# A change to a kernel

A Trainium2 kernel in Tile for eight cores. Each change is traced through the code before it is run; then its result is given, and at the end why.

## The inputs

From the reference program:

~~~python
kernel_name = 'mk_prb_d1_jaxref_r8_84eb24'
~~~

The reference program's inputs, by name, type and shape, before any split over the cores:

~~~text
L0_attn_hidden_states: bfloat16 [2, 1024, 256]
L0_attn_basis_q: bfloat16 [64, 256]
L0_attn_phase_q: bfloat16 [256, 64]
L0_attn_amp_q: bfloat16 [256, 64]
L0_attn_basis_k: bfloat16 [64, 256]
L0_attn_phase_k: bfloat16 [256, 64]
L0_attn_amp_k: bfloat16 [256, 64]
L0_attn_basis_v: bfloat16 [64, 256]
L0_attn_phase_v: bfloat16 [256, 64]
L0_attn_amp_v: bfloat16 [256, 64]
L0_attn_basis_o: bfloat16 [64, 256]
L0_attn_phase_o: bfloat16 [256, 64]
L0_attn_amp_o: bfloat16 [256, 64]
L0_ffn_w_norm: bfloat16 [256]
L0_ffn_w_router: bfloat16 [256, 32]
L0_ffn_w_gate: bfloat16 [32, 256, 176]
L0_ffn_w_up: bfloat16 [32, 256, 176]
L0_ffn_w_down: bfloat16 [32, 176, 256]
L0_ffn_sw_gate: bfloat16 [256, 704]
L0_ffn_sw_up: bfloat16 [256, 704]
L0_ffn_sw_down: bfloat16 [704, 256]
L0_ffn_w_shared_gate: bfloat16 [256, 1]
~~~

## The kernel

This version passes the check below.

~~~python
import numpy as np
import concourse.bass as bass
import concourse.tile as tile
from concourse import mybir
F32 = mybir.dt.float32
BF = mybir.dt.bfloat16
I32 = mybir.dt.int32
U32 = mybir.dt.uint32
ACT = mybir.ActivationFunctionType
ALU = mybir.AluOpType
AX = mybir.AxisListType
ET = mybir.EngineType
PSUM = bass.MemoryType.PSUM
DRAM = bass.MemoryType.DRAM
MAGIC = 12582912.0
H = 256
MAT = "qkvo"
def input_shard_spec():
    ep = ("core_a", "core_b", "hbm")
    return {
        "L0_ffn_w_gate": (ep, None, None),
        "L0_ffn_w_up": (ep, None, None),
        "L0_ffn_w_down": (ep, None, None),
    }
def _layout(parts):
    offs, n = {}, 0
    for name, w in parts:
        offs[name] = (n, w)
        n += w
    return offs, n
CB, NCB = _layout([("ident", 128), ("nident", 128), ("tris", 128), ("ones", 128), ("iota32", 32), ("iota16", 16), ("iota8", 8), ("tok", 32)])
CF, NCF = _layout([("mE", 64), ("mHi", 128), ("Esel", 4),
                   ("gE", 32), ("krow", 1), ("hm", 2)])
def _consts():
    p = np.arange(128)
    cb = np.zeros((128, NCB), np.float32)
    cf = np.zeros((128, NCF), np.float32)
    def put(a, lay, name, v):
        o, w = lay[name]
        a[:, o:o + w] = v
    put(cb, CB, "ident", np.eye(128))
    put(cb, CB, "nident", -np.eye(128))
    put(cb, CB, "tris", (p[:, None] < p[None, :]).astype(np.float32))
    put(cb, CB, "ones", 1.0)
    put(cb, CB, "iota32", np.arange(32)[None, :])
    put(cb, CB, "iota16", np.arange(16)[None, :])
    put(cb, CB, "iota8", np.arange(8)[None, :])
    cj = np.arange(16)
    put(cb, CB, "tok", np.concatenate([(cj % 2)[None, :] + 2 * p[:, None], (cj // 2 * 256)[None, :] + 0 * p[:, None]], 1))
    e_of, hi_of = p // 16, p % 16
    col = np.arange(64)
    put(cf, CF, "mE", (e_of[:, None] == col[None, :] % 32 // 8).astype(np.float32))
    col = np.arange(128)
    put(cf, CF, "mHi", (hi_of[:, None] == col[None, :] // 8).astype(np.float32))
    put(cf, CF, "Esel", (e_of[:, None] == np.arange(4)[None, :]).astype(np.float32))
    e = np.arange(32)
    put(cf, CF, "gE", (e // 4 * 512 + e % 4)[None, :])
    put(cf, CF, "krow", (p % 32 == 16).astype(np.float32)[:, None])
    put(cf, CF, "hm", 0.25 * (p[:, None] // 32 % 2 == np.arange(2)[None, :]))
    return cb, cf
def kernel(tc, ins, outs):
    nc = tc.nc
    I = {k.replace("L0_ffn_", "").replace("L0_attn_", ""): v for k, v in ins.items()}
    out = outs[0]
    pid = nc.partition_id()
    cb_np, cf_np = _consts()
    import ml_dtypes
    cb_d = nc.inline_tensor(cb_np.astype(ml_dtypes.bfloat16), name="own_cb")
    cf_d = nc.inline_tensor(cf_np, name="own_cf")
    groups = [list(range(8))]
    xflat = I["hidden_states"].rearrange("b s h -> (b s) h")
    with (
        tc.tile_pool(name="w", bufs=1) as wp,
        tc.tile_pool(name="d", bufs=1, space=DRAM) as dp,
        tc.tile_pool(name="psS", bufs=2, space=PSUM) as psS,
        tc.tile_pool(name="psT", bufs=2, space=PSUM) as psT,
        tc.tile_pool(name="psV", bufs=1, space=PSUM) as psV,
        tc.tile_pool(name="psM", bufs=1, space=PSUM) as psM,
        tc.tile_pool(name="work", bufs=2) as wk,
        tc.manual_schedule(engines={ET.PE, ET.DVE, ET.Activation, ET.Pool}),
    ):
        def T(shape, dt, name):
            return wp.tile(shape, dt, name=name)
        xb = T([128, 4, 2, H], BF, "xb")
        ph = T([128, 4, 2, 64], BF, "ph")
        am = T([128, 4, 2, 64], BF, "am")
        bas = T([64, 4, H], BF, "bas")
        cb = T([128, NCB], BF, "cb")
        cf = T([128, NCF], F32, "cf")
        wn = T([128, 2], BF, "wn")
        wr = T([128, 2, 33], BF, "wr")
        swg = T([128, 2, 704], BF, "swg")
        swu = T([128, 2, 704], BF, "swu")
        swd = T([128, 6, H], BF, "swd")
        wg = T([128, 4, 2, 176], BF, "wg")
        wu = T([128, 4, 2, 176], BF, "wu")
        wd = T([88, 4, 2, H], BF, "wd")
        def ld_ph(eng, i):
            eng.dma_start(out=ph[:, i], in_=I[f"phase_{MAT[i]}"].rearrange("(a p) h -> p a h", p=128))
        def ld_am(eng, i):
            eng.dma_start(out=am[:, i], in_=I[f"amp_{MAT[i]}"].rearrange("(a p) h -> p a h", p=128))
        def ld_bas(eng, i):
            eng.dma_start(out=bas[:, i], in_=I[f"basis_{MAT[i]}"][:, :])
        dmy = T([128, 1], F32, "dmy")
        wt = T([64, 2, 16, 32], BF, "wt")
        Va = T([128, 8, 16, 17], BF, "Va")
        Mz = T([128, 2, 4, 2, 128], BF, "Mz")
        mh = T([128, 10], F32, "mh")
        zz = T([128, 512], BF, "zz")
        nc.vector.memset(zz[:], 0.0)
        nc.vector.memset(dmy[:], 0.0)
        nc.vector.memset(mh[:], -0.5)
        nc.vector.memset(wt[:], 0.0)
        nc.vector.memset(Va[:, :, :, 16:17], 1.0)
        nc.vector.memset(Mz[:], 0.0)
        ld_ph(nc.scalar, 1)
        ld_ph(nc.scalar, 0)
        nc.scalar.dma_start(out=cb[:], in_=cb_d[:, :])
        ld_bas(nc.scalar, 1)
        ld_bas(nc.scalar, 0)
        nc.scalar.activation(out=dmy[:], in_=dmy[:], func=ACT.Sin)
        base = (pid // 4) * 1024
        for i in range(4):
            row = base + ((pid + i) % 4) * 256
            nc.sync.dma_start(
                out=xb[:, i], in_=xflat[bass.ds(row, 256), :].rearrange("(p j) h -> p j h", j=2))
        ld_am(nc.gpsimd, 1)
        ld_am(nc.gpsimd, 0)
        nc.gpsimd.dma_start(out=cf[:], in_=cf_d[:, :])
        nc.gpsimd.dma_start(out=wn[:], in_=I["w_norm"].rearrange("(a p) -> p a", p=128))
        nc.gpsimd.dma_start(out=wr[:, :, 0:32], in_=I["w_router"].rearrange("(a p) e -> p a e", p=128))
        nc.gpsimd.dma_start(out=wr[:, :, 32:33], in_=I["w_shared_gate"].rearrange("(a p) e -> p a e", p=128))
        ld_ph(nc.sync, 2)
        ld_ph(nc.sync, 3)
        ld_am(nc.sync, 2)
        ld_am(nc.sync, 3)
        ld_bas(nc.sync, 2)
        ld_bas(nc.sync, 3)
        for e in range(4):
            nc.sync.dma_start(out=wg[:, e], in_=I["w_gate"][e].rearrange("(a p) f -> p a f", p=128))
            nc.sync.dma_start(out=wu[:, e], in_=I["w_up"][e].rearrange("(a p) f -> p a f", p=128))
            nc.sync.dma_start(out=wd[:, e], in_=I["w_down"][e].rearrange("(f p) h -> p f h", p=88))
        nc.sync.dma_start(out=swg[:], in_=I["sw_gate"].rearrange("(a p) f -> p a f", p=128))
        nc.sync.dma_start(out=swu[:], in_=I["sw_up"].rearrange("(a p) f -> p a f", p=128))
        nc.sync.dma_start(out=swd[:, 0:5], in_=I["sw_down"][0:640].rearrange("(a p) h -> p a h", p=128))
        nc.sync.dma_start(out=swd[:64, 5], in_=I["sw_down"][640:704])
        def C(name, n=128):
            lay, t = (CB, cb) if name in CB else (CF, cf)
            o, w = lay[name]
            return t[:n, o:o + w]
        def pM(name):
            return psM.tile([128, 512], F32, tag="M", name=name)
        def pT(name):
            return psT.tile([128, 512], F32, tag="T", name=name)
        def pS(name):
            return psS.tile([128, 1024], F32, tag="S", name=name)
        y = T([128, 512], F32, "y")
        kk = T([128, 512], F32, "kk")
        sn = T([128, 512], F32, "sn")
        W = T([128, 4, 2, 64], BF, "W")
        def cos_a(i2, eng):
            c = slice(i2 * 256, i2 * 256 + 256)
            src = ph[:, 2 * i2:2 * i2 + 2].rearrange("p a b c -> p (a b c)")
            eng.tensor_scalar(out=y[:, c], in0=src, scalar1=float(1 / (2 * np.pi)), scalar2=0.25,
                              op0=ALU.mult, op1=ALU.add)
            eng.tensor_scalar(out=kk[:, c], in0=y[:, c], scalar1=MAGIC, scalar2=-MAGIC, op0=ALU.add, op1=ALU.add)
            eng.tensor_tensor(out=y[:, c], in0=y[:, c], in1=kk[:, c], op=ALU.subtract)
        def cos_s(i2):
            c = slice(i2 * 256, i2 * 256 + 256)
            nc.scalar.activation(out=sn[:, c], in_=y[:, c], func=ACT.Sin, scale=6.283185)
        def exp_table():
            nc.scalar.activation(out=dmy[:], in_=dmy[:], func=ACT.Exp)
        def cos_b(i2, eng):
            c = slice(i2 * 256, i2 * 256 + 256)
            eng.tensor_tensor(out=W[:, 2 * i2:2 * i2 + 2].rearrange("p a b c -> p (a b c)"), in0=sn[:, c],
                              in1=am[:, 2 * i2:2 * i2 + 2].rearrange("p a b c -> p (a b c)"), op=ALU.mult)
        st = T([128, 8, 6], F32, "st")
        mv = T([128, 8, 2], F32, "mv")
        nmr = T([128, 8], F32, "nmr")
        def xstats(i):
            for t in (2 * i, 2 * i + 1):
                nc.vector.bn_stats(out=st[:, t], in_=xb[:, t // 2, t % 2])
            for t in (2 * i, 2 * i + 1):
                nc.vector.bn_aggr(out=mv[:, t], in_=st[:, t])
        vv = T([128, 10], F32, "vv")
        rr_ = T([128, 10], F32, "rr_")
        rstd = rr_[:, 2:10]
        s_own = rr_[:, 0:2]
        def xrstd(i):
            c = slice(2 * i, 2 * i + 2)
            e = slice(2 + 2 * i, 4 + 2 * i)
            nc.vector.tensor_scalar(out=vv[:, e], in0=mv[:, c, 1], scalar1=1e-5, scalar2=None, op0=ALU.add)
            nc.gpsimd.tensor_tensor(out=rr_[:, e], in0=vv[:, e], in1=mh[:, e], op=ALU.pow)
        def x2scale():
            nc.vector.tensor_scalar(out=vv[:, 0:2], in0=mv[:, 0:2, 1], scalar1=1.0 + 1e-6, scalar2=1e-11,
                                    op0=ALU.mult, op1=ALU.add)
            nc.gpsimd.tensor_tensor(out=rr_[:, 0:2], in0=vv[:, 0:2], in1=mh[:, 0:2], op=ALU.pow)
        xn = T([128, 8, H], BF, "xn")
        xnT = T([128, 2, 1024], BF, "xnT")
        def xnorm(i, ts=(0, 1)):
            for t in ts:
                t += 2 * i
                nc.vector.tensor_scalar(out=xn[:, t], in0=xb[:, t // 2, t % 2], scalar1=mv[:, t, 0:1],
                                        scalar2=rstd[:, t:t + 1], op0=ALU.subtract, op1=ALU.mult)
        def xnorm_act(i):
            c = slice(2 * i, 2 * i + 2)
            nc.vector.scalar_tensor_tensor(out=nmr[:, c], in0=mv[:, c, 0], scalar=-1.0, in1=rstd[:, c],
                                           op0=ALU.mult, op1=ALU.mult)
            for t in (2 * i, 2 * i + 1):
                nc.scalar.activation(out=xn[:, t], in_=xb[:, t // 2, t % 2], func=ACT.Identity,
                                     scale=rstd[:, t:t + 1], bias=nmr[:, t:t + 1])
        def xtr(i, eng):
            ps = pT("psx")
            psb = ps[:, 0:256].bitcast(BF).rearrange("p (a t q) -> p a t q", a=2, t=2)
            for a in range(2):
                for t in range(2):
                    nc.tensor.transpose(psb[:, a, t], xn[:, 2 * i + t, a * 128:(a + 1) * 128], C("ident"))
            o = xnT[:, :, i * 256:(i + 1) * 256].rearrange("p a (t q) -> p a t q", t=2)
            if eng == "v":
                nc.vector.tensor_copy(out=o, in_=psb)
            else:
                nc.scalar.copy(o, psb)
        MTg = T([128, 4, 2, 2, 128], BF, "MTg")
        MTvo = T([128, 2, 2, H], BF, "MTvo")
        wt2 = T([64, 2, H], BF, "wt2")
        def w_tr(i2):
            ps = pM("psw")
            psb = ps[:64, 0:256].bitcast(BF)
            for m in range(2):
                for a in range(2):
                    nc.tensor.transpose(psb[:, m * 256 + a * 128:m * 256 + (a + 1) * 128], W[:, 2 * i2 + m, a], C("ident"))
            if i2 == 0:
                nc.scalar.copy(wt[:, :, :, 0:16], psb.rearrange("p (m h d) -> p m h d", m=2, d=16))
            else:
                nc.scalar.copy(wt2[:].rearrange("p m h -> p (m h)"), psb)
        def mt_g(g, ps):
            for m in range(2):
                for a in range(2):
                    c = (2 * m + a) * 128
                    nc.tensor.matmul(ps[:, c:c + 128], lhsT=bas[:, m, a * 128:(a + 1) * 128],
                                     rhs=wt[:, m, 4 * g:4 * g + 4].rearrange("p h d -> p (h d)"), start=True, stop=True)
            nc.scalar.copy(MTg[:, g].rearrange("p m a c -> p (m a c)"), ps[:, 0:512])
        def mt_vo(m, ps):
            for a in range(2):
                nc.tensor.matmul(ps[:, a * 256:(a + 1) * 256], lhsT=bas[:, 2 + m, a * 128:(a + 1) * 128],
                                 rhs=wt2[:, m], start=True, stop=True)
            nc.scalar.copy(MTvo[:, m].rearrange("p a c -> p (a c)"), ps[:, 0:512])
        KT = T([128, 4, 1024], BF, "KT")
        QTm = T([128, 4, 2, 256], BF, "QTm")
        QAm = T([128, 4, 2, 256], BF, "QAm")
        def kproj(g, hf, ps, eng):
            for a in range(2):
                nc.tensor.matmul(ps[:, 0:512], lhsT=MTg[:, g, 1, a], rhs=xnT[:, a, hf * 512:(hf + 1) * 512],
                                 start=(a == 0), stop=(a == 1))
            o = KT[:, g, hf * 512:(hf + 1) * 512]
            if eng == "vs":
                nc.vector.tensor_scalar(out=o[:, 0:256], in0=ps[:, 0:256], scalar1=C("krow"), scalar2=None, op0=ALU.add)
                nc.scalar.activation(out=o[:, 256:512], in_=ps[:, 256:512], func=ACT.Identity, bias=C("krow"))
            elif eng == "v":
                nc.vector.tensor_scalar(out=o, in0=ps[:, 0:512], scalar1=C("krow"), scalar2=None, op0=ALU.add)
            else:
                nc.scalar.activation(out=o, in_=ps[:, 0:512], func=ACT.Identity, bias=C("krow"))
        def qproj(g, ps):
            for a in range(2):
                nc.tensor.matmul(ps[:, 0:256], lhsT=MTg[:, g, 0, a], rhs=xnT[:, a, 0:256], start=(a == 0), stop=(a == 1))
            R["psq"] = ps
            q_ev(g, 0)
            if g > 0:
                q_ev(g, 1)
        def q_ev(g, sl):
            nc.scalar.activation(out=QTm[:, g, sl], in_=R["psq"][:, 0:256], func=ACT.Copy, scale=C("hm")[:, sl:sl + 1])
        def vproj(t2, ps):
            for t in range(2):
                kt = 2 * t2 + t
                for a in range(2):
                    nc.tensor.matmul(ps[:, t * 256:(t + 1) * 256], lhsT=xnT[:, a, kt * 128:(kt + 1) * 128],
                                     rhs=MTvo[:, 0, a], start=(a == 0), stop=(a == 1))
            nc.scalar.copy(Va[:, 2 * t2:2 * t2 + 2, :, 0:16], ps[:, 0:512].rearrange("p (t h d) -> p t h d", t=2, d=16))
        R = {}
        def warm(n):
            if "warm" not in R:
                R["warm"] = psV.tile([128, 512], F32, tag="V", name="warm")
            for _ in range(n):
                nc.tensor.matmul(R["warm"][:], lhsT=zz[:, 0:128], rhs=zz[:], start=True, stop=True)
        def warm_half(i):
            up = head(i)[2]
            r = slice(64 * (1 - up), 64 * (1 - up) + 64)
            ps = pM("wm") if up else R["warm"]
            for _ in range(2):
                nc.tensor.matmul(ps[:], lhsT=zz[r, 0:128], rhs=zz[r], start=True, stop=True)
                yield
        def prologue():
            warm(12)
            cos_a(0, nc.vector)
            cos_s(0)
            xstats(0)
            xrstd(0)
            cos_b(0, nc.vector)
            w_tr(0)
            warm(3)
            xstats(1)
            xrstd(1)
            mt_g(0, pM("psm0"))
            warm(1)
            xnorm(0)
            xtr(0, "s")
            warm(2)
            xstats(2)
            xrstd(2)
            xnorm_act(1)
            rt_xT()
            warm(3)
            xstats(3)
            xrstd(3)
            x2scale()
            rt_pool()
            xtr(1, "s")
            warm(2)
            xnorm(2)
            xnorm(3)
            xtr(2, "v")
            kproj(0, 0, pS("psk"), "s")
            xtr(3, "v")
            qproj(0, pM("psq"))
            cos_a(1, nc.gpsimd)
            warm(1)
            kproj(0, 1, pS("psk"), "vs")
            q_ev(0, 1)
            warm(1)
            rt_mm()
            warm(1)
        xs = T([128, 2, H], BF, "xs")
        xT = T([128, 2, 256], BF, "xT")
        x2T = T([128, 2, 256], BF, "x2T")
        wnf = T([128, 2], F32, "wnf")
        wrf = T([128, 2, 33], F32, "wrf")
        whl = T([128, 2, 2, 33], BF, "whl")
        csum = T([128, 33], F32, "csum")
        nmean = T([128, 2], F32, "nmean")
        lg = T([128, 2, 33], F32, "lg")
        m8 = T([128, 2, 8], F32, "m8")
        i8 = T([128, 2, 8], U32, "i8")
        idxf = T([128, 2, 4], BF, "idxf")
        eq = T([128, 2, 4, 32], BF, "eq")
        mk = T([128, 2, 32], BF, "mk")
        mk2 = T([128, 2, 2, 32], BF, "mk2")
        amask = T([128, 8, 2, 32], BF, "amask")
        def rt_pool():
            nc.gpsimd.tensor_scalar(out=nmean[:], in0=mv[:, 0:2, 0], scalar1=-1.0, scalar2=None, op0=ALU.mult)
            nc.gpsimd.tensor_copy(out=wnf[:], in_=wn[:])
            for a in range(2):
                nc.gpsimd.tensor_scalar(out=wrf[:, a], in0=wr[:, a], scalar1=wnf[:, a:a + 1], scalar2=None, op0=ALU.mult)
            nc.gpsimd.tensor_copy(out=whl[:, 0], in_=wrf[:])
            nc.gpsimd.tensor_tensor(out=whl[:, 1], in0=wrf[:], in1=whl[:, 0], op=ALU.subtract)
        def rt_xT():
            ps = pT("psxT")
            psb = ps[:, 0:256].bitcast(BF).rearrange("p (a t q) -> p a t q", a=2, t=2)
            for a in range(2):
                for t in range(2):
                    nc.tensor.transpose(psb[:, a, t], xb[:, 0, t, a * 128:(a + 1) * 128], C("ident"))
            nc.scalar.copy(xT[:].rearrange("p a (t q) -> p a t q", t=2), psb)
        def rt_mm():
            ps = pT("psr")
            R["ps"] = ps
            k = 0
            for a in range(2):
                for hl in range(2):
                    nc.tensor.matmul(ps[:, 0:33], lhsT=C("ones"), rhs=whl[:, hl, a], start=(k == 0), stop=(k == 3))
                    k += 1
            for j in range(2):
                k = 0
                for a in range(2):
                    for hl in range(2):
                        nc.tensor.matmul(ps[:, 64 + j * 33:97 + j * 33], lhsT=xT[:, a, j * 128:(j + 1) * 128],
                                         rhs=whl[:, hl, a], start=(k == 0), stop=(k == 3))
                        k += 1
            nc.scalar.copy(csum[:], ps[:, 0:33])
        def rt_top(k):
            ps = R["ps"]
            J = range(2)
            if k == 0:
                for j in J:
                    nc.vector.scalar_tensor_tensor(out=lg[:, j], in0=csum[:], scalar=nmean[:, j:j + 1],
                                                   in1=ps[:, 64 + j * 33:97 + j * 33], op0=ALU.mult, op1=ALU.add)
                for j in J:
                    nc.vector.max(out=m8[:, j], in_=lg[:, j, 0:32])
            if k == 1:
                for j in J:
                    nc.vector.max_index(out=i8[:, j], in_max=m8[:, j], in_values=lg[:, j, 0:32])
                nc.vector.tensor_copy(out=idxf[:], in_=i8[:, :, 0:4])
                iota32b = C("iota32").unsqueeze(1).unsqueeze(1).to_broadcast([128, 2, 4, 32])
                nc.vector.tensor_tensor(out=eq[:], in0=idxf[:].unsqueeze(3).to_broadcast([128, 2, 4, 32]), in1=iota32b,
                                        op=ALU.is_equal)
            if k == 2:
                nc.vector.tensor_tensor(out=mk2[:], in0=eq[:, :, 0:2], in1=eq[:, :, 2:4], op=ALU.add)
                nc.vector.tensor_tensor(out=mk[:], in0=mk2[:, :, 0], in1=mk2[:, :, 1], op=ALU.add)
        def rt_bcast():
            with tc.collective(replica_groups=groups, shared_outs=[amask[:]], sems=1) as cc:
                (recv,) = cc.sems
                inc = cc.remote_dma_broadcast_einops(amask[:], mk[:], remote_sem=recv, repeat="R p j e -> S p R j e")
                cc.wait_inc(recv, inc, acquire=[amask[:]])
        nm0 = T([128, 2], F32, "nm0")
        zs = T([128, 2], F32, "zs")
        ex = T([128, 2, 33], F32, "ex")
        w4 = T([128, 2, 4], F32, "w4")
        rz = T([128, 2], F32, "rz")
        sg = T([128, 2], F32, "sg")
        sgl = T([128, 2], F32, "sgl")
        def rt_nm():
            nc.gpsimd.tensor_tensor(out=nm0[:], in0=m8[:, :, 0], in1=s_own, op=ALU.mult)
            nc.gpsimd.tensor_scalar(out=nm0[:], in0=nm0[:], scalar1=-1.0, scalar2=None, op0=ALU.mult)
            nc.gpsimd.tensor_tensor(out=sgl[:], in0=lg[:, :, 32], in1=s_own, op=ALU.mult)
        def rt_w():
            for j in range(2):
                nc.scalar.activation(out=ex[:, j, 0:32], in_=lg[:, j, 0:32], func=ACT.Exp, bias=nm0[:, j:j + 1],
                                     scale=s_own[:, j:j + 1], accum_out=zs[:, j:j + 1])
                nc.scalar.activation(out=w4[:, j], in_=m8[:, j, 0:4], func=ACT.Exp, bias=nm0[:, j:j + 1],
                                     scale=s_own[:, j:j + 1])
            nc.scalar.activation(out=sg[:], in_=sgl[:], func=ACT.Tanh, scale=0.5)
            nc.gpsimd.tensor_scalar(out=sg[:], in0=sg[:], scalar1=0.25, scalar2=0.25, op0=ALU.mult, op1=ALU.add)
        def rt_w2():
            nc.vector.reciprocal(out=rz[:], in_=zs[:])
            for j in range(2):
                nc.gpsimd.tensor_scalar(out=w4[:, j], in0=w4[:, j], scalar1=rz[:, j:j + 1], scalar2=0.5,
                                        op0=ALU.mult, op1=ALU.mult)
        def x2_a():
            for j in range(2):
                nc.gpsimd.tensor_scalar(out=xs[:, j], in0=xb[:, 0, j], scalar1=mv[:, j, 0:1],
                                        scalar2=s_own[:, j:j + 1], op0=ALU.subtract, op1=ALU.mult)
        xtab = dp.tile([8, 128, 512], BF, name="xtab")
        def x2_bcast():
            with tc.collective(replica_groups=groups, shared_outs=[xtab[:]], sems=1) as cc:
                (recv,) = cc.sems
                inc = cc.remote_dma_broadcast_einops(xtab[:], xs[:].rearrange("p j h -> p (j h)"), remote_sem=recv,
                                                     repeat="R p f -> S R p f")
                cc.wait_inc(recv, inc, acquire=[xtab[:]])
        def x2_b():
            ps = pM("psx2")
            psb = ps[:, 0:256].bitcast(BF).rearrange("p (a t q) -> p a t q", a=2, t=2)
            for a in range(2):
                for t in range(2):
                    nc.tensor.transpose(psb[:, a, t], xs[:, t, a * 128:(a + 1) * 128], C("ident"))
            for a in range(2):
                nc.scalar.activation(out=x2T[:, a].rearrange("p (t q) -> p t q", t=2), in_=psb[:, a],
                                     func=ACT.Copy, scale=wnf[:, a:a + 1])
        pos = T([128, 8, 2, 32], F32, "pos")
        pm = T([128, 16, 4], F32, "pm")
        hi = T([128, 16, 4], F32, "hi")
        hib = T([128, 16, 4], BF, "hib")
        lo = T([128, 16, 4], F32, "lo")
        lob = T([128, 16, 4], BF, "lob")
        A = T([128, 16, 4, 16], BF, "A")
        Be = T([128, 16, 4, 8], BF, "Be")
        B = T([128, 16, 2, 4, 8], BF, "B")
        idx = T([128, 4], I32, "idx")
        xg = T([128, 4, H], BF, "xg")
        pid_p = nc.gpsimd.partition_id()
        am2 = T([128, 8, 32], BF, "am2")
        def po_am2():
            nc.gpsimd.tensor_tensor(out=am2[:], in0=amask[:, :, 0], in1=amask[:, :, 1], op=ALU.add)
        def po_mm():
            ps = pM("psp")
            R["psp"] = ps
            nc.tensor.matmul(ps[:, 0:256], lhsT=C("tris"), rhs=am2[:].rearrange("p c e -> p (c e)"), start=True, stop=False)
            for c in range(7):
                nc.tensor.matmul(ps[:, (c + 1) * 32:256], lhsT=C("ones"),
                                 rhs=am2[:, c].unsqueeze(1).to_broadcast([128, 7 - c, 32]), start=False, stop=(c == 6))
            psv = ps[:, 0:256].rearrange("p (c e) -> p c e", c=8)
            nc.scalar.copy(pos[:, :, 0], psv)
        def po_pool():
            nc.gpsimd.tensor_tensor(out=pos[:, :, 1], in0=pos[:, :, 0], in1=amask[:, :, 0], op=ALU.add)
            posl = pos[:].rearrange("p c j e -> p (c j) e")[:, :, bass.ds(pid_p * 4, 4)]
            mskl = amask[:].rearrange("p c j e -> p (c j) e")[:, :, bass.ds(pid_p * 4, 4)]
            nc.gpsimd.tensor_scalar(out=pm[:], in0=mskl, scalar1=-8192.0, scalar2=8192.0, op0=ALU.mult, op1=ALU.add)
            nc.gpsimd.tensor_tensor(out=pm[:], in0=pm[:], in1=posl, op=ALU.add)
            nc.gpsimd.tensor_scalar(out=hi[:], in0=pm[:], scalar1=0.125, scalar2=-0.4375, op0=ALU.mult, op1=ALU.add)
            nc.gpsimd.tensor_scalar(out=hib[:], in0=hi[:], scalar1=MAGIC, scalar2=-MAGIC, op0=ALU.add, op1=ALU.add)
            nc.gpsimd.tensor_scalar(out=lo[:], in0=hib[:], scalar1=-8.0, scalar2=None, op0=ALU.mult)
            nc.gpsimd.tensor_tensor(out=lob[:], in0=lo[:], in1=pm[:], op=ALU.add)
        def po_AB(k):
            if k == 0:
                nc.vector.tensor_tensor(
                    out=Be[:].rearrange("p c e h -> p (c e) h"),
                    in0=lob[:].rearrange("p c e -> p (c e)").unsqueeze(2).to_broadcast([128, 64, 8]),
                    in1=C("iota8").unsqueeze(1).to_broadcast([128, 64, 8]), op=ALU.is_equal)
            bev = Be[:].rearrange("p c e h -> p c (e h)")
            nc.gpsimd.tensor_tensor(out=B[:, :, k].rearrange("p c e h -> p c (e h)"), in0=bev,
                              in1=C("tok")[:, 16 * k:16 * k + 16].unsqueeze(2).to_broadcast([128, 16, 32]), op=ALU.mult)
            if k == 1:
                nc.vector.tensor_tensor(
                    out=A[:].rearrange("p c e h -> p (c e) h"),
                    in0=hib[:].rearrange("p c e -> p (c e)").unsqueeze(2).to_broadcast([128, 64, 16]),
                    in1=C("iota16").unsqueeze(1).to_broadcast([128, 64, 16]), op=ALU.is_equal)
        o1 = T([64, 2, 4, 8], F32, "o1")
        o2 = T([64, 8], F32, "o2")
        o3 = T([64, 16, 8], F32, "o3")
        def po_list():
            ps = pM("psi")
            R["psi"] = ps
            for c in range(16):
                nc.tensor.matmul(ps[:64, 0:64], lhsT=A[:, c].rearrange("p e h -> p (e h)"),
                                 rhs=B[:, c].rearrange("p k e h -> p (k e h)"), start=(c == 0), stop=(c == 15))
        def po_list2():
            ps = R["psi"]
            nc.vector.tensor_tensor(out=o1[:].rearrange("p k e l -> p (k e l)"), in0=ps[:64, 0:64], in1=C("mE", 64), op=ALU.mult)
            nc.vector.tensor_reduce(out=o2[:], in_=o1[:].rearrange("p k e l -> p l (k e)"), axis=AX.X, op=ALU.add)
            nc.vector.tensor_tensor(out=o3[:], in0=o2[:].unsqueeze(1).to_broadcast([64, 16, 8]),
                                    in1=C("mHi", 64).rearrange("p (a b) -> p a b", b=8), op=ALU.mult)
        def po_list3():
            ps = R["psi"]
            nc.tensor.matmul(ps[:, 128:132], lhsT=o3[:].rearrange("p a b -> p (a b)"), rhs=C("Esel", 64), start=True, stop=True)
            nc.vector.tensor_copy(out=idx[:], in_=ps[:, 128:132])
            for e in range(4):
                nc.gpsimd.indirect_dma_start(
                    out=xg[:, e], out_offset=None, in_=xtab[:].rearrange("c p (j h) -> (c p j) h", j=2),
                    in_offset=bass.IndirectOffsetOnAxis(ap=idx[:, e:e + 1], axis=0))
        Rw = T([128, 2, 32], F32, "Rw")
        R2 = T([128, 2, 32], F32, "R2")
        eqR = T([128, 2, 4, 32], F32, "eqR")
        rows = T([128, 2, 4], F32, "rows")
        vld = T([128, 2, 4], F32, "vld")
        rowi = T([128, 2, 4], I32, "rowi")
        def own_a():
            pos_own = pos[:].rearrange("p c j e -> p c (j e)")[:, bass.ds(pid_p, 1)]
            nc.gpsimd.tensor_scalar(out=Rw[:].rearrange("p j e -> p (j e)").unsqueeze(1), in0=pos_own, scalar1=127.5,
                                    scalar2=8192.0, op0=ALU.is_gt, op1=ALU.mult)
            nc.gpsimd.tensor_scalar(out=R2[:].rearrange("p j e -> p (j e)").unsqueeze(1), in0=pos_own, scalar1=4.0,
                                    scalar2=None, op0=ALU.mult)
            nc.gpsimd.tensor_tensor(out=Rw[:], in0=Rw[:], in1=R2[:], op=ALU.add)
            nc.gpsimd.tensor_tensor(out=Rw[:], in0=Rw[:], in1=C("gE").unsqueeze(1).to_broadcast([128, 2, 32]), op=ALU.add)
            for j in range(2):
                nc.gpsimd.tensor_tensor(out=eqR[:, j], in0=eq[:, j], in1=Rw[:, j].unsqueeze(1).to_broadcast([128, 4, 32]),
                                        op=ALU.mult)
        def own_b():
            nc.vector.tensor_reduce(out=rows[:], in_=eqR[:], axis=AX.X, op=ALU.add)
            nc.gpsimd.tensor_scalar(out=vld[:], in0=rows[:], scalar1=4095.5, scalar2=None, op0=ALU.is_lt)
            nc.gpsimd.tensor_tensor(out=w4[:], in0=w4[:], in1=vld[:], op=ALU.mult)
            nc.gpsimd.tensor_scalar(out=rows[:], in0=rows[:], scalar1=4095.0, scalar2=None, op0=ALU.min)
            nc.gpsimd.tensor_copy(out=rowi[:], in_=rows[:])
        dg = T([128, 2, 4, 128], BF, "dg")
        def own_c():
            for j in range(2):
                for kq in range(4):
                    nc.gpsimd.tensor_scalar(out=dg[:, j, kq], in0=C("ident"), scalar1=w4[:, j, kq:kq + 1], scalar2=None,
                                            op0=ALU.mult)
        xgT = T([128, 2, 4, 128], BF, "xgT")
        hT = T([88, 4, 2, 128], BF, "hT")
        Y = T([128, 4, H], BF, "Y")
        th = T([88, 4, 256], F32, "th")
        def ff_tr(a):
            ps = pM("psg")
            psb = ps[:, 0:256].bitcast(BF).rearrange("p (e q) -> p e q", e=4)
            for e in range(4):
                nc.tensor.transpose(psb[:, e], xg[:, e, a * 128:(a + 1) * 128], C("ident"))
            nc.scalar.activation(out=xgT[:, a], in_=psb, func=ACT.Copy, scale=wnf[:, a:a + 1])
        def ff_up(e):
            ps = pM("pse")
            R["pse"] = ps
            psq = ps[:].rearrange("p (u f q) -> p u f q", u=2, f=2)
            for u, wt_ in enumerate((wg, wu)):
                for f in range(2):
                    for a in range(2):
                        nc.tensor.matmul(psq[:88, u, f], lhsT=wt_[:, e, a, f * 88:f * 88 + 88], rhs=xgT[:, a, e],
                                         start=(a == 0), stop=(a == 1))
            nc.scalar.activation(out=th[:, e], in_=ps[:88, 0:256], func=ACT.Tanh, scale=0.5)
        def ff_act(e):
            ps = R["pse"]
            nc.vector.scalar_tensor_tensor(out=th[:, e], in0=th[:, e], scalar=1.0, in1=ps[:88, 0:256],
                                           op0=ALU.add, op1=ALU.mult)
            nc.vector.tensor_tensor(out=hT[:, e].rearrange("p f q -> p (f q)"), in0=th[:, e], in1=ps[:88, 256:512],
                                    op=ALU.mult)
        def ff_dn(e2):
            ps = pM("psy")
            for ee in range(2):
                e = e2 * 2 + ee
                for f in range(2):
                    nc.tensor.matmul(ps[:, ee * 256:(ee + 1) * 256], lhsT=hT[:, e, f], rhs=wd[:, e, f],
                                     start=(f == 0), stop=(f == 1))
            nc.scalar.copy(Y[:, 2 * e2:2 * e2 + 2].rearrange("p e h -> p (e h)"), ps[:])
        ytab = dp.tile([8, 128, 1024], BF, name="ytab")
        yk = T([128, 2, 4, H], BF, "yk")
        def ff_bcast():
            with tc.collective(replica_groups=groups, shared_outs=[ytab[:]], sems=1) as cc:
                (recv,) = cc.sems
                inc = cc.remote_dma_broadcast_einops(ytab[:], Y[:].rearrange("p e h -> p (e h)"), remote_sem=recv,
                                                     repeat="R p f -> S R p f")
                cc.wait_inc(recv, inc, acquire=[ytab[:]])
            ytf = ytab[:].rearrange("c p (e h) -> (c p e) h", e=4)
            for j in range(2):
                for kq in range(4):
                    nc.gpsimd.indirect_dma_start(
                        out=yk[:, j, kq], out_offset=None, in_=ytf,
                        in_offset=bass.IndirectOffsetOnAxis(ap=rowi[:, j, kq:kq + 1], axis=0))
        hs_ = T([128, 6, 256], BF, "hs")
        acc = T([128, 2, H], F32, "acc")
        xx = T([128, 2, H], F32, "xx")
        def sh_up(f):
            fn = 128 if f < 5 else 64
            ps = pS("pssh")
            R["pssh"] = ps
            for u, wt_ in enumerate((swg, swu)):
                for a in range(2):
                    nc.tensor.matmul(ps[:fn, u * 256:(u + 1) * 256], lhsT=wt_[:, a, f * 128:f * 128 + fn], rhs=x2T[:, a],
                                     start=(a == 0), stop=(a == 1))
            tt = wk.tile([128, 256], F32, tag="tt", name="tt")
            R["tt"] = tt
            nc.scalar.activation(out=tt[:fn], in_=ps[:fn, 0:256], func=ACT.Tanh, scale=0.5)
        def sh_act(f):
            fn = 128 if f < 5 else 64
            ps, tt = R["pssh"], R["tt"]
            nc.vector.scalar_tensor_tensor(out=tt[:fn], in0=tt[:fn], scalar=1.0, in1=ps[:fn, 0:256],
                                           op0=ALU.add, op1=ALU.mult)
            nc.vector.tensor_tensor(out=hs_[:fn, f], in0=tt[:fn], in1=ps[:fn, 256:512], op=ALU.mult)
        def sh_xx():
            nc.gpsimd.tensor_tensor(out=xx[:], in0=xb[:, 0], in1=xn[:, 0:2], op=ALU.add)
        def sh_dn():
            ps = pM("psd")
            R["psd"] = ps
            for j in range(2):
                for f in range(6):
                    fn = 128 if f < 5 else 64
                    nc.tensor.matmul(ps[:, j * 256:(j + 1) * 256], lhsT=hs_[:fn, f, j * 128:(j + 1) * 128],
                                     rhs=swd[:fn, f], start=(f == 0), stop=(f == 5))
        def sh_acc():
            ps = R["psd"]
            for j in range(2):
                nc.vector.scalar_tensor_tensor(out=acc[:, j], in0=ps[:, j * 256:(j + 1) * 256], scalar=sg[:, j:j + 1],
                                               in1=xx[:, j], op0=ALU.mult, op1=ALU.add)
        attn = T([128, 2, H], BF, "attn")
        rd = T([128, 2, 16], F32, "rd")
        aT = T([128, 2, 256], BF, "aT")
        PTs, PVs = {}, {}
        def head(i):
            g, r = divmod(i, 4)
            sl, up = divmod(r, 2)
            return g, sl, up, 4 * g + 2 * up + sl
        def a_S(i, qt):
            g, sl, up, h = head(i)
            r = slice(64 * up, 64 * up + 64)
            ps = pS("pss")
            for hf in range(2):
                nc.tensor.matmul(ps[:, hf * 512:(hf + 1) * 512], lhsT=QTm[r, g, sl, qt * 128:(qt + 1) * 128],
                                 rhs=KT[r, g, hf * 512:(hf + 1) * 512], start=True, stop=True)
                yield
            c = 64 * up + 32 * sl + 16
            nc.vector.tensor_reduce(out=Mz[:, qt, g, sl, c:c + 1], in_=ps[:], axis=AX.X, op=ALU.max)
        def a_QA(m):
            g, sl = divmod(m, 2)
            ps = pM("psqa")
            nc.tensor.matmul(ps[:, 0:256], lhsT=C("ident"), rhs=QTm[:, g, sl], start=True, stop=False)
            for qt in range(2):
                nc.tensor.matmul(ps[:, qt * 128:(qt + 1) * 128], lhsT=Mz[:, qt, g, sl], rhs=C("nident"), start=False,
                                 stop=(qt == 1))
            nc.scalar.copy(QAm[:, g, sl], ps[:, 0:256])
        def a_T(i, half):
            g, sl, up, h = head(i)
            r = slice(64 * up, 64 * up + 64)
            if half == 0:
                PTs[i] = wk.tile([128, 8, 256], BF, tag="PT", name="PT", bufs=3)
            PT = PTs[i]
            for t2 in (2 * half, 2 * half + 1):
                ps = pT("pst")
                for t in range(2):
                    kt = 2 * t2 + t
                    nc.tensor.matmul(ps[:, t * 256:(t + 1) * 256], lhsT=KT[r, g, kt * 128:(kt + 1) * 128],
                                     rhs=QAm[r, g, sl], start=True, stop=True)
                nc.scalar.activation(out=PT[:, 2 * t2:2 * t2 + 2].rearrange("p t q -> p (t q)"), in_=ps[:], func=ACT.Exp)
                yield
        def a_PV(i, qt):
            g, sl, up, h = head(i)
            if i % 8 == 0 and qt == 0:
                PVs[0] = psV.tile([128, 8, 2, 17], F32, tag="V", name="pv")
            pv, PT = PVs[0], PTs[i]
            for kt in range(8):
                nc.tensor.matmul(pv[:, h % 8, qt], lhsT=PT[:, kt, qt * 128:(qt + 1) * 128], rhs=Va[:, kt, h],
                                 start=(kt == 0), stop=(kt == 7))
            if i % 8 == 7 and qt == 1:
                b = h // 8
                nc.vector.reciprocal(out=rd[:, :, b * 8:(b + 1) * 8], in_=pv[:, :, :, 16].rearrange("p h q -> p q h"))
                for q in range(2):
                    nc.vector.tensor_tensor(
                        out=attn[:, q, b * 128:(b + 1) * 128].rearrange("p (h d) -> p h d", d=16),
                        in0=pv[:, :, q, 0:16],
                        in1=rd[:, q, b * 8:(b + 1) * 8].unsqueeze(2).to_broadcast([128, 8, 16]), op=ALU.mult)
        def a_tr(b):
            ps = pM("psat")
            psb = ps[:, 0:128].bitcast(BF)
            for t in range(2):
                nc.tensor.transpose(psb[:, t * 128:(t + 1) * 128], attn[:, t, b * 128:(b + 1) * 128], C("ident"))
            nc.scalar.copy(aT[:, b], psb)
        fin = T([128, 2, H], BF, "fin")
        every = T([128, 2, 8, H], BF, "every")
        def f_mm0():
            ps = pS("psf")
            R["psf"] = ps
            for j in range(2):
                nc.tensor.matmul(ps[:, j * 512:j * 512 + 256], lhsT=aT[:, 0, j * 128:(j + 1) * 128], rhs=MTvo[:, 1, 0],
                                 start=True, stop=False)
        def f_mm1():
            ps = R["psf"]
            for j in range(2):
                for kq in range(4):
                    nc.tensor.matmul(ps[:, j * 512:j * 512 + 256], lhsT=dg[:, j, kq], rhs=yk[:, j, kq], start=False, stop=False)
        pre_, post_ = {}, {}
        def pre(hs, *fns):
            pre_.setdefault(hs, []).extend(fns)
        def post(hs, *fns):
            post_.setdefault(hs, []).extend(fns)
        NH = 16
        LT = 10
        LV = 13
        prologue()
        for m in range(8):
            post(4 * m + 6, lambda m=m: a_QA(m))
        pre(0, lambda: rt_top(0))
        post(0, lambda: rt_top(1), lambda: rt_top(2), rt_bcast, rt_nm, x2_a, x2_bcast, lambda: mt_g(1, pT("psm")))
        post(1, lambda: cos_s(1), lambda: cos_b(1, nc.gpsimd), lambda: kproj(1, 0, pT("psk"), "s"))
        post(2, lambda: kproj(1, 1, pT("psk"), "s"), exp_table)
        post(3, lambda: w_tr(1), lambda: qproj(1, pT("psq")), po_am2)
        post(4, lambda: mt_vo(0, pT("psm")), po_mm, po_pool)
        post(5, lambda: vproj(0, pT("psv")))
        post(6, lambda: vproj(1, pT("psv")))
        post(7, lambda: vproj(2, pT("psv")), lambda: mt_g(2, pT("psm")))
        pre(8, lambda: po_AB(0))
        post(8, lambda: vproj(3, pT("psv")), lambda: mt_g(3, pT("psm")))
        pre(9, lambda: po_AB(1))
        post(9, rt_w, lambda: kproj(2, 0, pT("psk"), "s"))
        post(10, po_list)
        pre(11, po_list2)
        post(11, po_list3, rt_w2, own_a)
        post(12, lambda: kproj(2, 1, pM("psk"), "s"))
        post(13, lambda: qproj(2, pM("psq")), sh_xx)
        post(15, lambda: kproj(3, 0, pM("psk"), "s"))
        post(16, lambda: kproj(3, 1, pM("psk"), "s"))
        post(17, lambda: qproj(3, pM("psq")))
        pre(16, own_b)
        post(16, lambda: ff_tr(0), own_c)
        post(17, lambda: ff_tr(1))
        post(19, lambda: ff_up(0))
        pre(20, lambda: ff_act(0))
        post(20, lambda: ff_up(1))
        pre(21, lambda: ff_act(1))
        post(21, lambda: ff_up(2))
        pre(22, lambda: ff_act(2))
        post(23, lambda: ff_up(3))
        pre(24, lambda: ff_act(3))
        post(24, lambda: ff_dn(0))
        post(25, lambda: ff_dn(1), ff_bcast)
        post(27, x2_b)
        post(28, lambda: mt_vo(1, pM("psm")))
        for f in range(6):
            post(32 + f, lambda f=f: sh_up(f))
            pre(33 + f, lambda f=f: sh_act(f))
        post(38, sh_dn)
        pre(39, sh_acc)
        post(39, lambda: a_tr(0))
        post(40, f_mm0)
        post(42, f_mm1)
        for hs in range(2 * NH + LV):
            s, half = divmod(hs, 2)
            for fn in pre_.get(hs, []):
                fn()
            gs = []
            if s < NH:
                gs.append(a_S(s, half))
            if hs < LT:
                gs.append(warm_half(s))
            if 0 <= hs - LT < 2 * NH:
                gs.append(a_T(*divmod(hs - LT, 2)))
            for _ in range(3):
                for x in gs:
                    next(x, None)
            if 0 <= hs - LV < 2 * NH:
                a_PV(*divmod(hs - LV, 2))
            for fn in post_.get(hs, []):
                fn()
        ps = R["psf"]
        po_ = pM("psat")
        for j in range(2):
            psb = po_[:, j * 64:j * 64 + 64].bitcast(BF)
            nc.tensor.transpose(psb, attn[:, j, 128:256], C("ident"))
            nc.scalar.copy(aT[:, 1, j * 128:(j + 1) * 128], psb)
            nc.tensor.matmul(ps[:, j * 512:j * 512 + 256], lhsT=aT[:, 1, j * 128:(j + 1) * 128], rhs=MTvo[:, 1, 1],
                             start=False, stop=True)
            nc.vector.tensor_tensor(out=fin[:, j], in0=ps[:, j * 512:j * 512 + 256], in1=acc[:, j], op=ALU.add)
        of = out[:, :, :].rearrange("b (c p j) h -> p (b c) j h", p=128, j=2)
        with tc.collective(replica_groups=groups, shared_outs=[every[:]], sems=2) as cc:
            for j in range(2):
                inc = cc.remote_dma_broadcast_einops(every[:, j], fin[:, j], remote_sem=cc.sems[j], repeat="R p h -> S p R h")
            for j in range(2):
                cc.wait_inc(cc.sems[j], inc, acquire=[every[:, j]])
                nc.sync.dma_start(out=of[:, 0:4, j], in_=every[:, j, 0:4])
                nc.scalar.dma_start(out=of[:, 4:8, j], in_=every[:, j, 4:8])
~~~

## The check

Each version is built for the chip and then run in the instruction-level simulator with its race detector on. The run must end, and the outputs must be finite and agree with the reference within bounds. A version can fail by a data race, a semaphore race, a deadlock, NaN or inf, wrong values, a read of memory that it has not written, or a refusal by the build. The simulator fills memory that was never written with NaN and refuses most reads of bytes that still belong to an earlier tile. Tile gives a tile its slot at its first write; tiles of one tag take their slots in the order in which the code first writes them, while other ready work may be reordered; a deadlock over slots is found when the kernel is built.

## Change 1, to the kernel above

~~~diff
--- before.py
+++ after.py
@@ -507,8 +507,11 @@
             nc.vector.tensor_tensor(out=o3[:], in0=o2[:].unsqueeze(1).to_broadcast([64, 16, 8]),
                                     in1=C("mHi", 64).rearrange("p (a b) -> p a b", b=8), op=ALU.mult)
         def po_list3():
+            ps = pM("psi")
+            R["psi"] = ps
+            nc.tensor.matmul(ps[:, 128:132], lhsT=o3[:].rearrange("p a b -> p (a b)"), rhs=C("Esel", 64), start=True, stop=True)
+        def po_list4():
             ps = R["psi"]
-            nc.tensor.matmul(ps[:, 128:132], lhsT=o3[:].rearrange("p a b -> p (a b)"), rhs=C("Esel", 64), start=True, stop=True)
             nc.vector.tensor_copy(out=idx[:], in_=ps[:, 128:132])
             for e in range(4):
                 nc.gpsimd.indirect_dma_start(
@@ -713,41 +716,39 @@
         for m in range(8):
             post(4 * m + 6, lambda m=m: a_QA(m))
         pre(0, lambda: rt_top(0))
-        post(0, lambda: rt_top(1), lambda: rt_top(2), rt_bcast, rt_nm, x2_a, x2_bcast, lambda: mt_g(1, pT("psm")))
-        post(1, lambda: cos_s(1), lambda: cos_b(1, nc.gpsimd), lambda: kproj(1, 0, pT("psk"), "s"))
+        post(0, lambda: rt_top(1), lambda: cos_s(1), lambda: cos_b(1, nc.gpsimd), lambda: rt_top(2), rt_bcast, rt_nm,
+             x2_a, x2_bcast, lambda: mt_g(1, pT("psm")))
+        post(1, lambda: kproj(1, 0, pT("psk"), "s"))
         post(2, lambda: kproj(1, 1, pT("psk"), "s"), exp_table)
-        post(3, lambda: w_tr(1), lambda: qproj(1, pT("psq")), po_am2)
-        post(4, lambda: mt_vo(0, pT("psm")), po_mm, po_pool)
-        post(5, lambda: vproj(0, pT("psv")))
-        post(6, lambda: vproj(1, pT("psv")))
-        post(7, lambda: vproj(2, pT("psv")), lambda: mt_g(2, pT("psm")))
-        pre(8, lambda: po_AB(0))
-        post(8, lambda: vproj(3, pT("psv")), lambda: mt_g(3, pT("psm")))
-        pre(9, lambda: po_AB(1))
-        post(9, rt_w, lambda: kproj(2, 0, pT("psk"), "s"))
-        post(10, po_list)
-        pre(11, po_list2)
-        post(11, po_list3, rt_w2, own_a)
-        post(12, lambda: kproj(2, 1, pM("psk"), "s"))
+        post(3, lambda: qproj(1, pT("psq")), po_am2)
+        post(4, lambda: w_tr(1), lambda: mt_g(2, pT("psm")))
+        post(5, lambda: mt_vo(0, pT("psm")))
+        post(6, po_mm, po_pool, lambda: vproj(0, pT("psv")))
+        post(7, lambda: vproj(1, pT("psv")))
+        post(8, lambda: vproj(2, pT("psv")), lambda: mt_g(3, pT("psm")))
+        pre(9, lambda: po_AB(0))
+        post(9, lambda: vproj(3, pT("psv")), lambda: kproj(2, 0, pT("psk"), "s"))
+        pre(11, lambda: po_AB(1))
+        post(10, rt_w)
+        post(11, lambda: kproj(2, 1, pM("psk"), "s"))
+        post(12, po_list, rt_w2, own_a)
+        pre(13, po_list2)
         post(13, lambda: qproj(2, pM("psq")), sh_xx)
-        post(15, lambda: kproj(3, 0, pM("psk"), "s"))
-        post(16, lambda: kproj(3, 1, pM("psk"), "s"))
-        post(17, lambda: qproj(3, pM("psq")))
-        pre(16, own_b)
-        post(16, lambda: ff_tr(0), own_c)
-        post(17, lambda: ff_tr(1))
-        post(19, lambda: ff_up(0))
-        pre(20, lambda: ff_act(0))
-        post(20, lambda: ff_up(1))
-        pre(21, lambda: ff_act(1))
-        post(21, lambda: ff_up(2))
-        pre(22, lambda: ff_act(2))
-        post(23, lambda: ff_up(3))
-        pre(24, lambda: ff_act(3))
-        post(24, lambda: ff_dn(0))
-        post(25, lambda: ff_dn(1), ff_bcast)
-        post(27, x2_b)
-        post(28, lambda: mt_vo(1, pM("psm")))
+        post(15, po_list3)
+        pre(16, po_list4)
+        post(17, lambda: kproj(3, 0, pM("psk"), "s"))
+        pre(18, own_b)
+        post(18, lambda: kproj(3, 1, pM("psk"), "s"), own_c)
+        post(19, lambda: qproj(3, pM("psq")))
+        post(20, lambda: ff_tr(0))
+        post(21, lambda: ff_tr(1))
+        for k, e in ((22, 0), (24, 1), (25, 2), (27, 3)):
+            post(k, lambda e=e: ff_up(e))
+            pre(k + 1, lambda e=e: ff_act(e))
+        post(28, lambda: ff_dn(0))
+        post(29, lambda: ff_dn(1), ff_bcast)
+        post(31, x2_b)
+        post(32, lambda: mt_vo(1, pM("psm")))
         for f in range(6):
             post(32 + f, lambda f=f: sh_up(f))
             pre(33 + f, lambda f=f: sh_act(f))
~~~

### Trace

1. Hunks in order.
- `po_list3` now takes its own `pM("psi")` tile (tag M, one slot), rebinds `R["psi"]` and keeps the `Esel` matmul. The new `po_list4` holds the copy to `idx` and four indirect DMAs.
- `cos_s(1)` and `cos_b(1, nc.gpsimd)` move from post 1 to post 0, between `rt_top(1)` and `rt_top(2)`.
- `w_tr(1)` moves 3→4, `mt_vo(0)` 4→5, `po_mm` and `po_pool` 4→6, and the `vproj` calls to 6..9. `mt_g(2)` goes to post 4, and `mt_g(3)` stays at 8.
- `po_AB` moves to pre 9 and pre 11, `rt_w` to post 10, `po_list` to 12, `po_list2` to pre 13, `po_list3` to post 15 and `po_list4` to pre 16.
- `kproj(2,1)` moves to 11, and the group-3 projections to 17, 18 and 19. `own_a` is at 12, `own_b` at pre 18 and `own_c` at post 18.
- `ff_tr` moves to 20/21, `ff_up` to 22/24/25/27 with each `ff_act` one later, `ff_dn` to 28/29, `x2_b` to 31 and `mt_vo(1)` to 32.

2. The `psi` split. `po_list` writes `ps[:64, 0:64]` at post 12, and `po_list2` reads it at pre 13 through `R["psi"]`. Post 12's other entries, `rt_w2` and `own_a`, take no M tile, so the first `psi` finishes before `qproj(2, pM("psq"))` at post 13.
The second `psi` is written at post 15. Does anything take M before the read at pre 16? Post 15 holds only `po_list3`, since `a_QA(2)` is at 4·2+6 = 14. The next thing run is pre 16, whose sole entry is `po_list4`. The live range is clean, and `R["psi"]` names the new tile there.

3. Does `po_list4` read PSUM that the new tile never had written? `lhsT` is `o3` as [64, 128], so the output covers 128 partitions at columns 128:132, exactly what `idx` copies. `start=True` begins the group, which per the Trainium skill clears the bits of that bank and overwrites. `o3` was written at pre 13. DVE reads PSUM legally and writes int32 to SBUF, as before.

4. The M tag has one slot, so no slot cycle appears if each tile's last access precedes the next tile's first write in code order. Listing from post 4:
- hs 4: `psw` (written and copied in one call). `head(2)` has up = 0, so there is no `wm`; the hs-4 `warm_half` uses `R["warm"]`.
- hs 6: `wm` (head 3, up 1) inside the generators, then `psqa` from `a_QA(0)`, then `psp` from `po_mm`, copied at once.
- hs 7: `wm`. hs 10: `psqa`. hs 11: `psk`. hs 12: `psi`, read at pre 13. hs 13: `psq`, with both `q_ev` calls inside since g = 2 > 0. hs 14: `psqa`. hs 15: `psi`, read at pre 16.
- hs 17: `psk`. hs 18: `psqa` then `psk`. hs 19: `psq`. hs 20, 21: `psg`.
- hs 22: `a_QA(4)` was registered first, so `psqa` closes before `pse`; `ff_act(0)` reads `pse` at pre 23.
- hs 24: `pse`, read at pre 25. hs 25: `pse`, read at pre 26, ahead of `a_QA(5)` at post 26. hs 27: `pse`, read at pre 28, ahead of `psy`.
- hs 28, 29: `psy`. hs 30: `psqa`. hs 31: `psx2`. hs 32: `psm`. hs 34: `psqa`. hs 38: `psd`, read at pre 39, then `psat`.
No tile is interleaved with its successor, so no slot cycle appears.

5. Tags T, S and V. `psr` is read by `rt_top(0)` at pre 0 and `csum` before that; later T users each evacuate within their call. `kproj(2,0)` at post 9 precedes the first `a_T` at hs 10, and no later call names `pT`. `sh_up(0)` at post 32 follows the last `a_S` at hs 31. V passes from `warm` (hs ≤ 9) to `pv` at hs 13.

6. Phase chain. `cos_s(1)` reads `y` from `cos_a(1, nc.gpsimd)` in the prologue. `cos_b(1)` writes `W[:, 2:4]` at post 0, `w_tr(1)` reads it at post 4 into `wt2`, and `mt_vo(0)` reads that at 5 to make `MTvo[:,0]`. `vproj(0..3)` at 6..9 use it and fill `Va`. The first `a_PV` is at hs 13. Sin still comes before `exp_table` at post 2. Pool waits for ACT inside `cos_b` ahead of `rt_bcast`, but that ACT Sin waits on nothing after it, so the chain runs one way.

7. Projections. `mt_g(2)` at 4 reads `wt`, from `w_tr(0)`. `kproj(2,·)` at 9 and 11 and `qproj(2)` at 13 precede `a_S(8, 0)` at hs 16. Would group 3 be late? `mt_g(3)` is at 8, `kproj(3,·)` at 17 and 18, `qproj(3)` at 19, and head 12 starts at hs 24. `a_QA(6)` at 30 reads `QTm[:,3,0]` then. Group 1 ends at post 3, with head 4 at hs 8.

8. Routing chain. `amask` arrives under `cc.wait_inc(... acquire=[amask[:]])`. `po_am2` is at post 3, `po_mm` at 6 and `po_pool` right after, giving `hib` and `lob`. `po_AB(0)` at pre 9 writes `Be` and `B[:, :, 0]`; `po_AB(1)` at pre 11 writes `B[:, :, 1]` and `A`. `po_list` at 12 reads both complete. At hs 16 the gather reads `xtab`, acquired in `x2_bcast`, and fills all four `xg[:, e]` before `ff_tr` at 20.

9. Weights. `rt_w` at post 10 writes `w4`, `zs` and `sg`; `nm0` and `sgl` came at post 0. `rt_w2` scales at 12, `own_a` makes `eqR` at 12, `own_b` masks `w4` and writes `rowi` at pre 18, and `own_c` builds `dg` at post 18. The order needed is kept. `ff_bcast` at 29 reads `rowi` and a full `Y` (from `ff_dn(0)` at 28 and `ff_dn(1)` before it); `yk` is consumed by `f_mm1` at 42.

10. FFN and tail. For e = 0, 1, 2, 3 the pairs are (22, 23), (24, 25), (25, 26) and (27, 28); `R["pse"]` is never rebound between them, and `lambda e=e` binds the value. `ff_dn(0)` at 28 follows `ff_act(1)`, and also `ff_act(3)` at pre 28. `x2T` is written at 31, before `sh_up(0)` at 32. `MTvo[:,1]` is written at 32, before `f_mm0` at 40.

11. Cross-engine cycles and collectives. Every wait found points backward in code order on each engine. The three mid-kernel broadcasts keep their order on all cores, and no semaphore lines changed. No tile was added to SBUF.

12. Weighing. No fault surfaced. The riskiest new access is `po_list4`'s read of the second `psi` at pre 16, which is closed by post 15 containing only `po_list3` and pre 16 only `po_list4`. The residue is hidden builder behaviour around the moved broadcasts. The forecast is a pass.

Verdict before the run: it passes the check (chance of passing: 90 in 100).

### Result

The version passed the check.

## Why change 1 passed

A near version deadlocked:

~~~text
concourse.bass_interp.DeadlockException: Deadlock detected!
Tile psqa_724 (needed by I-725, InstMatmult from kernel.py::652) is waiting for a slot of tag 'M' of pool 'psM' (bufs=1); all of that tag's slots are held by psi_653.
If the tiles on a line above must be live at the same time, raise bufs= for their tag or give some of them another tag.
Core 0, ins I-726, InstMatmult from kernel.py::654 deadlocked waiting for instruction I-725, InstMatmult from kernel.py::652 to start in instruction I-726
Core 0, ins I-727, InstMatmult from kernel.py::654 deadlocked waiting for instruction I-726, InstMatmult from kernel.py::654 to start in instruction I-727
[cut]
~~~

From that version to this one:

~~~diff
--- before.py
+++ after.py
@@ -508,5 +508,6 @@
                                     in1=C("mHi", 64).rearrange("p (a b) -> p a b", b=8), op=ALU.mult)
         def po_list3():
-            ps = R["psi"]
+            ps = pM("psi")
+            R["psi"] = ps
             nc.tensor.matmul(ps[:, 128:132], lhsT=o3[:].rearrange("p a b -> p (a b)"), rhs=C("Esel", 64), start=True, stop=True)
         def po_list4():
@@ -727,13 +728,13 @@
         post(8, lambda: vproj(2, pT("psv")), lambda: mt_g(3, pT("psm")))
         pre(9, lambda: po_AB(0))
-        post(9, lambda: vproj(3, pT("psv")), rt_w)
+        post(9, lambda: vproj(3, pT("psv")), lambda: kproj(2, 0, pT("psk"), "s"))
         pre(11, lambda: po_AB(1))
-        post(11, lambda: kproj(2, 0, pM("psk"), "s"))
+        post(10, rt_w)
+        post(11, lambda: kproj(2, 1, pM("psk"), "s"))
         post(12, po_list, rt_w2, own_a)
-        pre(14, po_list2)
-        post(14, po_list3)
-        pre(15, po_list4)
-        post(15, lambda: kproj(2, 1, pM("psk"), "s"), sh_xx)
-        post(11, lambda: qproj(2, pM("psq")))
+        pre(13, po_list2)
+        post(13, lambda: qproj(2, pM("psq")), sh_xx)
+        post(15, po_list3)
+        pre(16, po_list4)
         post(17, lambda: kproj(3, 0, pM("psk"), "s"))
         pre(18, own_b)
~~~

The risk lies in tag M: `psM` has `bufs=1`, and the routing list needs PSUM in two bursts, `po_list` and then the `Esel` matmul. Here each burst has its own tile. `po_list` writes the first `psi` at post 12 and `po_list2` reads it at pre 13, before `qproj(2, pM("psq"))`. `a_QA(2)` uses the slot at post 14 (4·2+6). `po_list3` then runs `ps = pM("psi")` at post 15, and `po_list4` copies it at pre 16, before any other M tile.

In the near version `po_list3` used `ps = R["psi"]`, so one tile lived from `po_list` at post 12 to `po_list4` at pre 15. Post 14 ran `a_QA(2)` first, because the `a_QA` loop registers ahead of the other calls, and `po_list3` only after it. The message says `psqa_724` waits for tag M while `psi_653` holds it. It is that pair, since `a_QA(2)` is the only call that takes a new M tile between `po_list` at post 12 and `po_list4` at pre 15: `psqa` waits for `psi`'s last read, which needs the `Esel` matmul placed behind `psqa` in PE's code order. The deciding rule comes from the message and the stated check: with one slot, a tile must be finished before the next tile of its tag is first written.

On a chip. No chip run of this version is shown, and a pass in the simulator leaves that open.

The trace in hindsight. The forecast was right. Steps 2 and 4 decided it: they placed both `psi` lifetimes around `a_QA(2)` at post 14, and the recount of the M order agrees. Step 5 has one false clause: "no later call names `pT`". `a_T` runs `ps = pT("pst")` from hs 10 to 41. That does not change the verdict, since each such tile is read by its Exp activation in the same pass. The pass settles step 12's doubt about builder behaviour around the moved broadcasts, for the build and the simulator only. No step rested on left-out lines.

To carry over. When calls that share a one-slot PSUM tag are moved to new steps, list every tile's first write and last access in registration order, including loops registered earlier such as `a_QA`. A tile kept alive through `R[...]` across another tile's first write can deadlock.
